# Decoder block: masked self-attention, cross-attention, feed-forward, then one more cross-attention

A Trainium2 kernel in raw Bass, and a series of changes to it. Each change is traced through the code, then its result is given.

The kernel runs 48 units, one per layer and batch row, in slots of four steps, and every engine walks the same list `steps`. The tensor engine computes scores for the maxima `LEAD` slots ahead, then scores shifted by those maxima, then the products with V, while `group_task` projects Q, K and V and runs the feed-forward for groups of four units through the bank `BK_G`. The scalar engine takes exponentials and empties banks, and the vector engine reduces maxima, normalizes and splits Q and K into bf16 parts together with the pool engine. The sync engine stacks those parts into `qst` and `kst` by DMA. Counting semaphores such as `g_evac`, `max_done`, `stacked` and `norm_done` are the only order between engines, and also guard reuse of a buffer on one engine.

## The inputs

The reference program's inputs, by name, type and shape:

~~~text
x: float32 [16, 128, 128]
ctx_1024: float32 [16, 128, 128]
mask_Bx1x1xS2_if1: int32 [16, 1, 1, 128]
mask_Bx1xSxS2_if1: int32 [16, 1, 128, 128]
L0_xattn_sa_wq: float32 [128, 128]
L0_xattn_sa_bq: float32 [128]
L0_xattn_sa_wk: float32 [128, 128]
L0_xattn_sa_bk: float32 [128]
L0_xattn_sa_wv: float32 [128, 128]
L0_xattn_sa_bv: float32 [128]
L0_xattn_sa_wo: float32 [128, 128]
L0_xattn_sa_bo: float32 [128]
L0_xattn_ca_wq: float32 [128, 128]
L0_xattn_ca_bq: float32 [128]
L0_xattn_ca_wk: float32 [128, 128]
L0_xattn_ca_bk: float32 [128]
L0_xattn_ca_wv: float32 [128, 128]
L0_xattn_ca_bv: float32 [128]
L0_xattn_ca_wo: float32 [128, 128]
L0_xattn_ca_bo: float32 [128]
L0_xattn_ffn_w1: float32 [512, 128]
L0_xattn_ffn_b1: float32 [512]
L0_xattn_ffn_w2: float32 [128, 512]
L0_xattn_ffn_b2: float32 [128]
L0_xattn_ln1_g: float32 [128]
L0_xattn_ln1_b: float32 [128]
L0_xattn_ln2_g: float32 [128]
L0_xattn_ln2_b: float32 [128]
L0_xattn_ln3_g: float32 [128]
L0_xattn_ln3_b: float32 [128]
L1_xattn_Wq: float32 [128, 128]
L1_xattn_bq: float32 [128]
L1_xattn_Wk: float32 [128, 128]
L1_xattn_bk: float32 [128]
L1_xattn_Wv: float32 [128, 128]
L1_xattn_bv: float32 [128]
L1_xattn_Wo: float32 [128, 128]
L1_xattn_bo: float32 [128]
L1_xattn_ln_gamma: float32 [128]
L1_xattn_ln_beta: float32 [128]
~~~

## The kernel

This version passes the check below.

~~~python
import concourse.bass as bass
from concourse import mybir
from contextlib import ExitStack
F32 = mybir.dt.float32
BF16 = mybir.dt.bfloat16
I32 = mybir.dt.int32
U32 = mybir.dt.uint32
ALU = mybir.AluOpType
ACT = mybir.ActivationFunctionType
AX = mybir.AxisListType
B, S, D, H, DK, FF = 16, 128, 128, 16, 8, 512
PAIRS = H // 2
LAYERS = 3
GB = 4
GT = GB * S
NG = B // GB
UNITS, GROUPS = LAYERS * B, LAYERS * NG
CH = H // 4
NPROD = 6
Q_PART = [0, 0, 0, 1, 1, 2]
K_PART = [0, 1, 2, 0, 1, 0]
MASK_ROW = 16 * NPROD
MAX_ROW = MASK_ROW + 1
K_SCORES = MAX_ROW
SCALE = float(1.0 / DK ** 0.5)
NEG = -float(2 ** 30)
EPS = 1e-5
STACKS = 3
PROBS = 6
LEAD = 3
WQ, WK, WV, WO, W1, W2 = 0, 3 * D, 6 * D, 9 * D, 12 * D, 12 * D + FF
WCOLS = W2 + FF
VBQ, VBK, VBV, VB1, VG, VB = 0, 3, 6, 9, 13, 16
VCOLS = 19
R_BOSA, R_G, R_B, R_BO = 0, 1, 5, 9
ROWS = 12
BK_S, BK_ST, BK_PV, BK_X, BK_G, BK_Y = 0, 2, 4, 5, 6, 7
def schedule():
    tasks = []
    for g in range(GROUPS):
        s = 4 * g
        tasks += [(s - 8, 2, "K", g), (s - 8, 3, "V", g), (s - 7, 3, "Q", g)]
        if g < NG:
            tasks += [(s - 7, 1, "A", g)]
        else:
            tasks += [(s - 7, 2, "X", g)]
        if g >= 2 * NG:
            tasks += [(s - 9, 0, "FX", g), (s - 9, 1, "H0", g), (s - 9, 2, "H1", g), (s - 9, 3, "H2", g),
                      (s - 8, 0, "H3", g), (s - 8, 1, "F2", g)]
    return sorted(tasks)
def build(nc, x_tok, x_t, ctx_t, mask_k, mask_qk, weights, vectors, rows, k_rows, q_rows, ident_in, out):
    tasks = schedule()
    index = {(kind, g): n for n, (_, _, kind, g) in enumerate(tasks)}
    at = {(slot, step): (kind, g) for slot, step, kind, g in tasks}
    first_slot, last_slot = -8, UNITS + 3
    steps = [(s, i) for s in range(first_slot, last_slot + 1) for i in range(CH)]
    ctx = ExitStack()
    with ctx:
        def sb(name, shape, dt=F32):
            return ctx.enter_context(nc.sbuf_tensor(name, shape, dt))
        def sem(name):
            return ctx.enter_context(nc.semaphore(name))
        w = sb("w", [128, WCOLS])
        vec = sb("vec", [128, VCOLS])
        row = sb("row", [128, ROWS, D])
        ident = sb("ident", [128, 128])
        identb = sb("identb", [128, 128], BF16)
        xt = sb("xt", [128, B * S])
        ct = sb("ct", [128, B * S])
        res = sb("res", [128, B, D])
        norm = sb("norm", [128, B, D])
        rsum = sb("rsum", [128, 2, GB, D])
        stat = sb("stat", [128, GB, 6])
        mv = sb("mv", [128, GB, 2])
        fstat = sb("fstat", [128, GB, 6])
        fmv = sb("fmv", [128, GB, 2])
        rstd = sb("rstd", [128, 2, GB])
        vareps = sb("vareps", [128, 2, GB])
        mhalf = sb("mhalf", [128, GB])
        xg = sb("xg", [128, GT])
        hid = sb("hid", [128, 4, GT])
        qst = [sb(f"qst{n}", [128, PAIRS, GT], BF16) for n in range(STACKS)]
        kst = [sb(f"kst{n}", [128, PAIRS, 2, GT], BF16) for n in range(STACKS)]
        vst = [sb(f"vst{n}", [128, GB, H, 32]) for n in range(STACKS)]
        full = {m: sb(f"full{m}", [128, GT]) for m in "QK"}
        rest = {m: sb(f"rest{m}", [128, GT]) for m in "QK"}
        part = {m: sb(f"part{m}", [128, 3, GT], BF16) for m in "QK"}
        probs = sb("probs", [128, PROBS, 4, S])
        qscale = sb("qscale", [128, GT])
        cscale = sb("cscale", [128, B])
        anyk = sb("anyk", [128, B], BF16)
        anyf = sb("anyf", [128, B])
        mqk = sb("mqk", [128, B, S], BF16)
        mk = sb("mk", [128, B, S], BF16)
        zrow = sb("zrow", [1, GT], BF16)
        negm = sb("negm", [128, LEAD, H])
        nrest = sb("nrest", [128, 2, H])
        nparts = sb("nparts", [128, 2, 3, H], BF16)
        mt = sb("mt", [48, 2, S], BF16)
        o9 = sb("o9", [128, CH, S])
        rec = sb("rec", [128, H])
        onorm = sb("onorm", [128, D])
        onT = sb("onT", [128, S])
        fin = sb("fin", [128, 2, GB, D])
        ps = ctx.enter_context(nc.psum_tensor("ps", [128, 8, 512], F32))
        mqk_in = norm[:, :, :].bitcast(I32)
        mk_in = hid[:, :, :].bitcast(I32).rearrange("p a (b k) -> p (a b) k", k=S)
        ld_w, ld_vec, ld_row, ld_id = sem("ld_w"), sem("ld_vec"), sem("ld_row"), sem("ld_id")
        ld_x, ld_c, ld_res, ld_mqk, ld_mk = sem("ld_x"), sem("ld_c"), sem("ld_res"), sem("ld_mqk"), sem("ld_mk")
        zeroed = [sem(f"zeroed{n}") for n in range(STACKS)]
        ld_rows = [sem(f"ld_rows{n}") for n in range(STACKS)]
        stacked = [sem(f"stacked{n}") for n in range(STACKS)]
        ident_ready, const_ready, masks_ready = sem("ident_ready"), sem("const_ready"), sem("masks_ready")
        mask_step, bias_rows = sem("mask_step"), sem("bias_rows")
        g_ready, g_evac = sem("g_ready"), sem("g_evac")
        s_ready, max_done = sem("s_ready"), sem("max_done")
        nparts_step, nparts_done, mt_ready, mt_evac = sem("nparts_step"), sem("nparts_done"), sem("mt_ready"), sem("mt_evac")
        max_loaded = [sem("max_loaded0"), sem("max_loaded1")]
        st_ready, exp_done, pv_done, o9_evac = sem("st_ready"), sem("exp_done"), sem("pv_done"), sem("o9_evac")
        ox_ready, rec_done, onorm_done, ot_ready, ot_evac = (
            sem("ox_ready"), sem("rec_done"), sem("onorm_done"), sem("ot_ready"), sem("ot_evac"))
        wo_ready, resid_done, stat_done, mv_done = sem("wo_ready"), sem("resid_done"), sem("stat_done"), sem("mv_done")
        fres_done, fstat_done, fmv_done = sem("fres_done"), sem("fstat_done"), sem("fmv_done")
        vareps_done, rstd_done, norm_done, gain_done, res_done = (
            sem("vareps_done"), sem("rstd_done"), sem("norm_done"), sem("gain_done"), sem("res_done"))
        p1 = {m: sem(f"part1_{m}") for m in "QK"}
        r1 = {m: sem(f"rest_{m}") for m in "QK"}
        p2 = {m: sem(f"part2_{m}") for m in "QK"}
        p3 = {m: sem(f"part3_{m}") for m in "QK"}
        fin_ready, stored = sem("fin_ready"), [sem("stored0"), sem("stored1")]
        def dmas_before(g):
            return sum(18 + (1 if mask_dma(o) else 0) for o in range(g % STACKS, g, STACKS))
        def mask_dma(g):
            return NG <= g < 2 * NG or 2 * NG <= g < 2 * NG + STACKS
        def all_stacked(g):
            return 16 * (dmas_before(g) + 18 + (1 if mask_dma(g) else 0))
        def norm_index(layer, g):
            return norm_order.index((layer, g))
        norm_order = []
        for s, i in steps:
            u = s - 3
            if i == 2 and 0 <= u < UNITS and u % 4 == 3:
                norm_order.append((u // B, (u // 4) % NG))
            if i == 0 and at.get((s - 1, 1), ("", 0))[0] == "F2":
                norm_order.append(("F", at[s - 1, 1][1] % NG))
        res_order = [(0, g) for g in range(NG)]
        for layer, g in norm_order:
            if layer != 2:
                res_order.append(({0: 1, 1: "F", "F": 2}[layer], g))
        source = {1: 0, 2: "F"}
        block = ctx.enter_context(nc.Block())
        @block.sync
        def _(sp):
            sp.dma_start(xt[:, :], x_t).then_inc(ld_x, 16)
            sp.dma_start(w[:, :], weights).then_inc(ld_w, 16)
            sp.dma_start(vec[:, :], vectors).then_inc(ld_vec, 16)
            sp.dma_start(ident[:, :], ident_in).then_inc(ld_id, 16)
            sp.dma_start(mqk_in, mask_qk.rearrange("b q k -> q b k")).then_inc(ld_mqk, 16)
            for n in range(STACKS):
                sp.wait_ge(zeroed[n], 2)
                sp.dma_start(kst[n][MASK_ROW:128, :, :, :], k_rows).then_inc(ld_rows[n], 16)
                sp.dma_start(qst[n][MASK_ROW:128, :, :], q_rows).then_inc(ld_rows[n], 16)
                if n == 0:
                    sp.dma_start(res[:, :, :], x_tok.rearrange("b t d -> t b d")).then_inc(ld_res, 16)
                    sp.dma_start(row[:, :, :], rows.partition_broadcast(128)).then_inc(ld_row, 16)
                if n == 1:
                    sp.dma_start(ct[:, :], ctx_t).then_inc(ld_c, 16)
                    sp.dma_start(mk_in, mask_k.partition_broadcast(128)).then_inc(ld_mk, 16)
            def stack_free(g):
                if g >= STACKS:
                    sp.wait_ge(st_ready, 4 * CH * (g - STACKS + 1))
                else:
                    sp.wait_ge(ld_rows[g], 32)
            def stack_k(g, c):
                for a in range(2):
                    sp.dma_start(kst[g % STACKS][16 * c + 8 * a:16 * c + 8 * a + 8, :, a, :],
                                 part["K"][64 * a:64 * a + 64, K_PART[c], :]).then_inc(stacked[g % STACKS], 16)
            def stack_q(g, c):
                sp.dma_start(qst[g % STACKS][16 * c:16 * c + 16, :, :],
                             part["Q"][:, Q_PART[c], :]).then_inc(stacked[g % STACKS], 16)
            for s, i in steps:
                if i == 3 and 0 <= s + 2 < UNITS:
                    u = s + 2
                    g, b = u // 4, u % 4
                    sp.wait_ge(mt_evac, u + 1)
                    sp.dma_start(qst[g % STACKS][MAX_ROW:MAX_ROW + 6, :, b * S:(b + 1) * S],
                                 mt[:, u % 2, :]).then_inc(max_loaded[u % 2], 16)
                if (s + 7) % 4 == 0 and i == 3 or (s + 6) % 4 == 0 and i < 3:
                    g, n = ((s + 7) // 4, 0) if i == 3 else ((s + 6) // 4, i + 1)
                    if 0 <= g < GROUPS and n < 3:
                        if n == 0:
                            stack_free(g)
                            sp.wait_ge(p3["K"], g + 1)
                            if mask_dma(g):
                                src = zrow[0:1, :]
                                if g < 2 * NG:
                                    sp.wait_ge(bias_rows, 1)
                                    src = mk[0:1, :, :].rearrange("p b k -> p (b k)")[:, (g % NG) * GT:(g % NG + 1) * GT]
                                sp.dma_start(kst[g % STACKS][MASK_ROW:MASK_ROW + 1, :, :, :].rearrange("o p a t -> o (p a) t"),
                                             src.unsqueeze(1).to_broadcast([1, 2 * PAIRS, GT])).then_inc(stacked[g % STACKS], 16)
                        stack_k(g, 2 * n)
                        stack_k(g, 2 * n + 1)
                if (s + 5) % 4 == 0 and i < 3:
                    g = (s + 5) // 4
                    if 0 <= g < GROUPS:
                        if i == 0:
                            sp.wait_ge(p3["Q"], g + 1)
                        stack_q(g, 2 * i)
                        stack_q(g, 2 * i + 1)
                if i == 3 and 0 <= s - 3 and s - 3 < UNITS and s - 3 >= 2 * B and (s - 3) % 4 == 3:
                    g = (s - 3 - 2 * B) // 4
                    sp.wait_ge(fin_ready, g + 1)
                    sp.dma_start(out[GB * g:GB * g + GB].rearrange("b t d -> t b d"),
                                 fin[:, g % 2, :, :]).then_inc(stored[g % 2], 16)
            sp.wait_ge(stored[0], 16 * (NG // 2))
            sp.wait_ge(stored[1], 16 * (NG // 2))
        @block.tensor
        def _(pe):
            mm = nc.tensor.matmul
            def scores(u, i):
                g, b, n = u // 4, u % 4, CH * u + i
                q, k, tok = qst[g % STACKS], kst[g % STACKS], slice(b * S, (b + 1) * S)
                if b == 0 and i == 0:
                    pe.wait_ge(stacked[g % STACKS], all_stacked(g))
                    if g < STACKS:
                        pe.wait_ge(ld_rows[g], 32)
                if n >= 2:
                    pe.wait_ge(max_done, n - 1)
                bank = ps[:, BK_S + n % 2, :]
                masked = u < B
                if masked:
                    if n == 0:
                        pe.wait_ge(masks_ready, 1)
                        pe.wait_ge(ident_ready, 1)
                    mm(bank.rearrange("p (h k) -> p h k", h=4), identb[:, :],
                       mqk[:, u, :].unsqueeze(1).to_broadcast([128, 4, S]), start=True, stop=False, skip_group_check=True)
                for j in range(2):
                    p = 2 * i + j
                    last = mm(bank[:, 256 * j:256 * j + 256].rearrange("p (a k) -> p a k", a=2), q[0:K_SCORES, p, tok],
                              k[0:K_SCORES, p, :, tok], start=not masked, stop=True, skip_group_check=True)
                last.then_inc(s_ready, 1)
            def shifted_scores(u, i):
                g, b, n = u // 4, u % 4, CH * u + i
                q, k, tok = qst[g % STACKS], kst[g % STACKS], slice(b * S, (b + 1) * S)
                if i == 0:
                    pe.wait_ge(max_loaded[u % 2], 16 * (u // 2 + 1))
                if n >= 2:
                    pe.wait_ge(exp_done, n - 1)
                bank = ps[:, BK_ST + n % 2, :]
                masked = u < B
                if masked:
                    mm(bank.rearrange("p (h q) -> p h q", h=4), mqk[:, u, :],
                       identb[:, :].unsqueeze(1).to_broadcast([128, 4, S]), start=True, stop=False, skip_group_check=True)
                for c in range(4):
                    p, a = 2 * i + c // 2, c % 2
                    last = mm(bank[:, c * S:(c + 1) * S], k[:, p, a, tok], q[:, p, tok],
                              start=not masked, stop=True, skip_group_check=True)
                last.then_inc(st_ready, 1)
            def values(n):
                u, i = n // CH, n % CH
                g, b = u // 4, u % 4
                pe.wait_ge(exp_done, n + 1)
                if i == 0:
                    if b == 0:
                        pe.wait_ge(g_evac, index["V", g] + 1)
                    if u > 0:
                        pe.wait_ge(o9_evac, u)
                    else:
                        pe.wait_ge(const_ready, 1)
                for c in range(4):
                    last = mm(ps[32 * c:32 * c + 32, BK_PV, i * S:(i + 1) * S], vst[g % STACKS][:, b, 4 * i + c, :],
                              probs[:, n % PROBS, c, :], start=True, stop=True, tile_position=(0, 32 * c))
                last.then_inc(pv_done, 1)
            def transposed_rows(source_rows, g, n):
                pe.wait_ge(norm_done, n + 1)
                for b in range(GB):
                    last = nc.tensor.transpose(ps[:, BK_G, b * S:(b + 1) * S], source_rows[:, GB * (g % NG) + b, :], ident[:, :])
                return last
            def group_task(kind, g):
                layer, gg = g // NG, g % NG
                n = index[kind, g]
                if n > 0:
                    pe.wait_ge(g_evac, n)
                bank = ps[:, BK_G, :]
                ctxs = xt if layer == 0 else ct
                tok = slice(gg * GT, (gg + 1) * GT)
                if kind in "KV" and g == NG:
                    pe.wait_ge(ld_c, 16)
                if kind == "A":
                    pe.wait_ge(mask_step, 2)
                    pe.wait_ge(ident_ready, 1)
                    for b in range(GB):
                        last = mm(bank[:, b * S:(b + 1) * S], anyk[:, GB * gg + b:GB * gg + b + 1].to_broadcast([128, 128]),
                                  identb[:, :], start=True, stop=True)
                elif kind == "K":
                    if g == 0:
                        pe.wait_ge(ld_w, 16)
                        pe.wait_ge(ld_x, 16)
                    last = mm(bank, w[:, WK + layer * D:WK + (layer + 1) * D], ctxs[:, tok], start=True, stop=True)
                elif kind == "V":
                    for b in range(GB):
                        last = mm(bank[:, b * D:(b + 1) * D], ctxs[:, (GB * gg + b) * S:(GB * gg + b + 1) * S],
                                  w[:, WV + layer * D:WV + (layer + 1) * D], start=True, stop=True)
                elif kind == "Q":
                    if layer > 0:
                        pe.wait_ge(g_evac, index["X", g] + 1)
                    src = xt[:, tok] if layer == 0 else xg[:, :]
                    last = mm(bank, w[:, WQ + layer * D:WQ + (layer + 1) * D], src, start=True, stop=True)
                elif kind == "X":
                    last = transposed_rows(norm, g, norm_index(source[layer], gg))
                elif kind == "FX":
                    last = transposed_rows(norm, g, norm_index(1, gg))
                elif kind[0] == "H":
                    j = int(kind[1])
                    pe.wait_ge(g_evac, index["FX", g] + 1)
                    last = mm(bank, w[:, W1 + j * 128:W1 + (j + 1) * 128], xg[:, :], start=True, stop=True)
                else:
                    pe.wait_ge(g_evac, index["H3", g] + 1)
                    for b in range(GB):
                        for j in range(4):
                            last = mm(bank[:, b * D:(b + 1) * D], hid[:, j, b * S:(b + 1) * S],
                                      w[:, W2 + j * D:W2 + (j + 1) * D], start=j == 0, stop=j == 3)
                last.then_inc(g_ready, 1)
            for s, i in steps:
                if 0 <= s + LEAD < UNITS:
                    scores(s + LEAD, i)
                if 0 <= s < UNITS:
                    shifted_scores(s, i)
                n = CH * s + i - 2
                if 0 <= n < CH * UNITS:
                    values(n)
                if i == 2 and 0 <= s + 2 < UNITS:
                    u = s + 2
                    pe.wait_ge(nparts_done, u + 1)
                    if u > 3:
                        pe.wait_ge(onorm_done, u - 3)
                    elif u > 0:
                        pe.wait_ge(mt_evac, u)
                    if u == 0:
                        pe.wait_ge(ident_ready, 1)
                    nc.tensor.transpose(ps[0:48, BK_X, 0:S // 2].bitcast(BF16), nparts[:, u % 2, :, :].rearrange("p n h -> p (n h)"),
                                        identb[:, :]).then_inc(mt_ready, 1)
                if i == 3 and 0 <= s - 1 < UNITS:
                    u = s - 1
                    pe.wait_ge(o9_evac, u + 1)
                    pe.wait_ge(mt_evac, min(u + 4, UNITS))
                    if u == 0:
                        pe.wait_ge(ld_id, 16)
                    for j in range(CH):
                        last = nc.tensor.transpose(ps[:, BK_X, j * S:(j + 1) * S], o9[:, j, :], ident[:, :])
                    last.then_inc(ox_ready, 1)
                if i == 1 and 0 <= s - 2 < UNITS:
                    u = s - 2
                    pe.wait_ge(onorm_done, u + 1)
                    if u > 0:
                        pe.wait_ge(resid_done, u)
                    nc.tensor.transpose(ps[:, BK_Y, 0:S], onorm[:, :], ident[:, :]).then_inc(ot_ready, 1)
                if i == 3 and 0 <= s - 2 < UNITS:
                    u = s - 2
                    layer = u // B
                    pe.wait_ge(ot_evac, u + 1)
                    mm(ps[:, BK_Y, S:2 * S], onT[:, :], w[:, WO + layer * D:WO + (layer + 1) * D],
                       start=True, stop=True).then_inc(wo_ready, 1)
                if (s, i) in at:
                    group_task(*at[s, i])
        @block.scalar
        def _(act):
            def evacuate(kind, g):
                layer, gg, n = g // NG, g % NG, index[kind, g]
                bank = ps[:, BK_G, :]
                if kind in ("Q", "F2"):
                    return
                act.wait_ge(g_ready, n + 1)
                if kind == "A":
                    if g > 0:
                        act.wait_ge(g_evac, index["Q", g - 1] + 1)
                    i_ = nc.scalar.activation(qscale[:, :], bank, ACT.Copy, scale=SCALE)
                elif kind == "K":
                    if g == 0:
                        act.wait_ge(ld_vec, 16)
                    else:
                        act.wait_ge(r1["K"], g)
                    i_ = nc.scalar.activation(full["K"][:, :], bank, ACT.Identity, bias=vec[:, VBK + layer:VBK + layer + 1])
                elif kind == "V":
                    if g >= STACKS:
                        act.wait_ge(pv_done, 4 * CH * (g - STACKS + 1))
                    if g == 0:
                        act.wait_ge(const_ready, 1)
                    i_ = nc.scalar.activation(vst[g % STACKS][:, :, :, 0:DK].rearrange("p b h d -> p (b h) d"),
                                              bank.rearrange("p (n d) -> p n d", d=DK), ACT.Copy)
                elif kind in ("X", "FX"):
                    m = 1 if kind == "FX" else (0 if layer == 1 else 2)
                    i_ = nc.scalar.activation(xg[:, :], bank, ACT.Identity, scale=vec[:, VG + m:VG + m + 1],
                                              bias=vec[:, VB + m:VB + m + 1])
                else:
                    j = int(kind[1])
                    i_ = nc.scalar.activation(hid[:, j, :], bank, ACT.Relu, bias=vec[:, VB1 + j:VB1 + j + 1])
                i_.then_inc(g_evac, 1)
            for s, i in steps:
                if i == 2 and 0 <= s - 1 < UNITS:
                    u = s - 1
                    act.wait_ge(pv_done, CH * (u + 1))
                    if u > 0:
                        act.wait_ge(ox_ready, u)
                    nc.scalar.activation(o9[:, :, :].rearrange("p c q -> p (c q)"), ps[:, BK_PV, :], ACT.Copy).then_inc(o9_evac, 1)
                if 0 <= s < UNITS:
                    n = CH * s + i
                    act.wait_ge(st_ready, n + 1)
                    if n >= PROBS:
                        act.wait_ge(pv_done, n - PROBS + 1)
                    nc.scalar.activation(probs[:, n % PROBS, :, :].rearrange("p h q -> p (h q)"),
                                         ps[:, BK_ST + n % 2, :], ACT.Exp).then_inc(exp_done, 1)
                if (s, i) in at:
                    evacuate(*at[s, i])
                if i == 2 and 0 <= s + 2 < UNITS:
                    u = s + 2
                    act.wait_ge(mt_ready, u + 1)
                    if u >= 2:
                        act.wait_ge(max_loaded[u % 2], 16 * (u // 2))
                    nc.scalar.activation(mt[:, u % 2, :], ps[0:48, BK_X, 0:S // 2].bitcast(BF16), ACT.Copy).then_inc(mt_evac, 1)
                if i == 2 and 0 <= s - 2 < UNITS:
                    u = s - 2
                    act.wait_ge(ot_ready, u + 1)
                    if u > 0:
                        act.wait_ge(wo_ready, u)
                    nc.scalar.activation(onT[:, :], ps[:, BK_Y, 0:S], ACT.Identity,
                                         bias=vec[:, VBV + u // B:VBV + u // B + 1]).then_inc(ot_evac, 1)
        @block.vector
        def _(dve):
            v = nc.vector
            v.memset(kst[0][:, :, :, :].rearrange("p n a t -> p (n a t)").bitcast(U32), 0).then_inc(zeroed[0], 1)
            v.memset(qst[0][:, :, :].rearrange("p n t -> p (n t)").bitcast(U32), 0).then_inc(zeroed[0], 1)
            dve.wait_ge(ld_id, 16)
            v.tensor_copy(identb[:, :], ident[:, :]).then_inc(ident_ready, 1)
            dve.wait_ge(ld_mqk, 16)
            v.tensor_scalar(mqk[:, :, :], mqk_in, 0.0, NEG, ALU.is_equal, ALU.mult).then_inc(masks_ready, 1)
            dve.wait_ge(masks_ready, 1)
            v.tensor_reduce(anyf[:, :], mqk[:, :, :], AX.X, ALU.max).then_inc(mask_step, 1)
            dve.wait_ge(mask_step, 1)
            v.tensor_scalar(anyk[:, :], anyf[:, :], 0.0, None, ALU.is_ge).then_inc(mask_step, 1)
            def key_mask():
                dve.wait_ge(ld_mk, 16)
                v.tensor_scalar(mk[:, :, :], mk_in, 0.0, NEG, ALU.is_equal, ALU.mult).then_inc(bias_rows, 1)
                dve.wait_ge(bias_rows, 1)
                dve.wait_ge(mask_step, 2)
                v.tensor_reduce(anyf[:, :], mk[:, :, :], AX.X, ALU.max).then_inc(mask_step, 1)
                dve.wait_ge(mask_step, 3)
                v.tensor_scalar(cscale[:, :], anyf[:, :], 0.0, SCALE, ALU.is_ge, ALU.mult).then_inc(mask_step, 1)
            def normalize(n, sums, stats, group):
                dve.wait_ge(rstd_done, n + 1)
                for b in range(GB):
                    last = v.tensor_scalar(norm[:, GB * group + b, :], sums[:, b, :], stats[:, b, 0:1],
                                           rstd[:, n % 2, b:b + 1], ALU.subtract, ALU.mult)
                last.then_inc(norm_done, 1)
            def first_part(m, g):
                if m == "K":
                    dve.wait_ge(g_evac, index["K", g] + 1)
                else:
                    dve.wait_ge(g_evac, index["Q", g] + 1)
                if g > 0:
                    dve.wait_ge(stacked[(g - 1) % STACKS], all_stacked(g - 1))
                v.tensor_copy(part[m][:, 0, :], full[m][:, :]).then_inc(p1[m], 1)
            def second_part(m, g):
                dve.wait_ge(r1[m], g + 1)
                v.tensor_copy(part[m][:, 1, :], rest[m][:, :]).then_inc(p2[m], 1)
            for s, i in steps:
                if 0 <= s + LEAD < UNITS:
                    u = s + LEAD
                    n = CH * u + i
                    dve.wait_ge(s_ready, n + 1)
                    if i == 0 and u >= LEAD:
                        dve.wait_ge(nparts_done, u - LEAD + 1)
                    v.tensor_reduce(negm[:, u % LEAD, 4 * i:4 * i + 4], ps[:, BK_S + n % 2, :].rearrange("p (h k) -> p h k", h=4),
                                    AX.X, ALU.max, negate=True).then_inc(max_done, 1)
                u, un = s - 3, s - 2
                if i == 0 and 0 <= u < UNITS:
                    g, b = u // 4, u % 4
                    dve.wait_ge(wo_ready, u + 1)
                    if b == 0:
                        dve.wait_ge(res_done, res_order.index((u // B, g % NG)) + 1)
                        if g > 0:
                            dve.wait_ge(norm_done, norm_index((g - 1) // NG, (g - 1) % NG) + 1)
                    v.tensor_tensor(rsum[:, 0, b, :], ps[:, BK_Y, S:2 * S], res[:, GB * (g % NG) + b, :], ALU.add)\
                        .then_inc(resid_done, 1)
                if i == 0 and 0 <= un < UNITS:
                    view = ps[:, BK_X, :].rearrange("p (h e) -> p h e", e=32)
                    dve.wait_ge(ox_ready, un + 1)
                    v.reciprocal(rec[:, :].unsqueeze(2), view[:, :, DK:DK + 1]).then_inc(rec_done, 1)
                if i == 0 and 0 <= u < UNITS:
                    dve.wait_ge(resid_done, u + 1)
                    v.bn_stats(stat[:, b, :], rsum[:, 0, b, :]).then_inc(stat_done, 1)
                if i == 0 and 0 <= un < UNITS:
                    dve.wait_ge(rec_done, un + 1)
                    if un > 0:
                        dve.wait_ge(ot_ready, un)
                    v.tensor_tensor(onorm[:, :].rearrange("p (h d) -> p h d", d=DK), view[:, :, 0:DK],
                                    rec[:, :].unsqueeze(2).to_broadcast([128, H, DK]), ALU.mult).then_inc(onorm_done, 1)
                if i == 0 and 0 <= u < UNITS:
                    dve.wait_ge(stat_done, u + 1)
                    v.bn_aggr(mv[:, b, :], stat[:, b, :]).then_inc(mv_done, 1)
                if i == 2 and 0 <= s - 3 < UNITS and (s - 3) % 4 == 3:
                    u = s - 3
                    layer, gg = u // B, (u // 4) % NG
                    dve.wait_ge(mv_done, u + 1)
                    if layer == 0 and gg == 0:
                        dve.wait_ge(masks_ready, 1)
                    if layer > 0:
                        before = ("F" if layer == 2 else layer - 1, gg)
                        dve.wait_ge(gain_done, norm_order.index(before) + 2)
                    normalize(norm_index(layer, gg), rsum[:, 0, :, :], mv, gg)
                kind, g = at.get((s, i), ("", 0))
                if kind == "Q":
                    layer = g // NG
                    dve.wait_ge(g_ready, index["Q", g] + 1)
                    if g > 0:
                        dve.wait_ge(r1["Q"], g)
                    bank = ps[:, BK_G, :]
                    bias = vec[:, VBQ + layer:VBQ + layer + 1]
                    if g == 0:
                        dve.wait_ge(ld_vec, 16)
                    if layer == 0:
                        dve.wait_ge(g_evac, index["A", g] + 1)
                        i_ = v.scalar_tensor_tensor(full["Q"][:, :], bank, bias, qscale[:, :], ALU.add, ALU.mult)
                    elif layer == 1:
                        if g == NG:
                            dve.wait_ge(mask_step, 4)
                        i_ = v.scalar_tensor_tensor(
                            full["Q"][:, :].rearrange("p (b t) -> p b t", b=GB), bank.rearrange("p (b t) -> p b t", b=GB), bias,
                            cscale[:, GB * (g % NG):GB * (g % NG) + GB].unsqueeze(2).to_broadcast([128, GB, S]), ALU.add, ALU.mult)
                    else:
                        i_ = v.tensor_scalar(full["Q"][:, :], bank, bias, SCALE, ALU.add, ALU.mult)
                    i_.then_inc(g_evac, 1)
                if kind == "F2":
                    gg, n = g % NG, g - 2 * NG
                    dve.wait_ge(g_ready, index["F2", g] + 1)
                    dve.wait_ge(res_done, res_order.index(("F", gg)) + 1)
                    v.tensor_tensor(rsum[:, 1, :, :].rearrange("p b d -> p (b d)"), ps[:, BK_G, :],
                                    res[:, GB * gg:GB * gg + GB, :].rearrange("p b d -> p (b d)"), ALU.add).then_inc(g_evac, 1)
                    dve.wait_ge(g_evac, index["F2", g] + 1)
                    for b in range(GB):
                        last = v.bn_stats(fstat[:, b, :], rsum[:, 1, b, :])
                    last.then_inc(fstat_done, 1)
                    dve.wait_ge(fstat_done, n + 1)
                    for b in range(GB):
                        last = v.bn_aggr(fmv[:, b, :], fstat[:, b, :])
                    last.then_inc(fmv_done, 1)
                if i == 0 and at.get((s - 1, 1), ("", 0))[0] == "F2":
                    g = at[s - 1, 1][1]
                    dve.wait_ge(gain_done, norm_index(1, g % NG) + 2)
                    dve.wait_ge(fmv_done, g - 2 * NG + 1)
                    normalize(norm_index("F", g % NG), rsum[:, 1, :, :], fmv, g % NG)
                for m, slot, step, do in (("K", 7, 0, first_part), ("K", 7, 2, second_part),
                                          ("Q", 6, 1, first_part), ("Q", 6, 3, second_part)):
                    if i == step and (s + slot) % 4 == 0 and 0 <= (s + slot) // 4 < GROUPS:
                        do(m, (s + slot) // 4)
                if s == -1 and i == 0:
                    key_mask()
        @block.gpsimd
        def _(pool):
            gp = nc.gpsimd
            for n in range(STACKS):
                last = gp.memset(vst[n][:, :, :, DK:32].rearrange("p b h d -> p (b h) d"), 1.0)
                if n == 0:
                    gp.memset(mhalf[:, :], -0.5)
                    gp.memset(zrow[:, :], 0.0)
                if n > 0:
                    gp.memset(kst[n][:, :, :, :].rearrange("p n a t -> p (n a t)").bitcast(U32), 0).then_inc(zeroed[n], 1)
                    gp.memset(qst[n][:, :, :].rearrange("p n t -> p (n t)").bitcast(U32), 0).then_inc(zeroed[n], 1)
            last.then_inc(const_ready, 1)
            def gain_row(j):
                return row[:, R_G + j, :].unsqueeze(1).to_broadcast([128, GB, D])
            def offset_row(j):
                return row[:, R_B + j, :].unsqueeze(1).to_broadcast([128, GB, D])
            pool.wait_ge(ld_row, 16)
            for j in range(3):
                last = gp.tensor_tensor(row[:, R_B + j, :], row[:, R_B + j, :], row[:, R_BO + j, :], ALU.add)
            last.then_inc(gain_done, 1)
            pool.wait_ge(ld_res, 16)
            for g in range(NG):
                gp.tensor_tensor(res[:, GB * g:GB * g + GB, :], res[:, GB * g:GB * g + GB, :],
                                 row[:, R_BOSA, :].unsqueeze(1).to_broadcast([128, GB, D]), ALU.add).then_inc(res_done, 1)
            def deviation(n, stats):
                if n > 1:
                    pool.wait_ge(norm_done, n - 1)
                gp.tensor_scalar(vareps[:, n % 2, :].unsqueeze(2), stats[:, :, 1:2], EPS, None, ALU.add).then_inc(vareps_done, 1)
                pool.wait_ge(vareps_done, n + 1)
                gp.tensor_tensor(rstd[:, n % 2, :], vareps[:, n % 2, :], mhalf[:, :], ALU.pow).then_inc(rstd_done, 1)
            def affine(n, layer, gg):
                j = {0: 0, 1: 1, "F": 2, 2: 3}[layer]
                pool.wait_ge(norm_done, n + 1)
                if layer == 2:
                    dst = fin[:, gg % 2, :, :]
                    if gg >= 2:
                        pool.wait_ge(stored[gg % 2], 16 * (gg // 2))
                else:
                    dst = res[:, GB * gg:GB * gg + GB, :]
                gp.tensor_tensor(dst, norm[:, GB * gg:GB * gg + GB, :], gain_row(j), ALU.mult).then_inc(gain_done, 1)
                pool.wait_ge(gain_done, n + 2)
                gp.tensor_tensor(dst, dst, offset_row(j), ALU.add).then_inc(fin_ready if layer == 2 else res_done, 1)
            for s, i in steps:
                if i == 0 and 0 <= s + 2 < UNITS:
                    u = s + 2
                    heads = negm[:, u % LEAD, :].rearrange("p (n a) -> p a n", a=2)
                    left = nrest[:, u % 2, :].rearrange("p (a n) -> p a n", a=2)
                    pt = [nparts[:, u % 2, n, :].rearrange("p (a n) -> p a n", a=2) for n in range(3)]
                    pool.wait_ge(max_done, CH * (u + 1))
                    if u > 1:
                        pool.wait_ge(mt_ready, u - 1)
                    gp.tensor_copy(pt[0], heads).then_inc(nparts_step, 1)
                    pool.wait_ge(nparts_step, 3 * u + 1)
                    gp.tensor_tensor(left, heads, pt[0], ALU.subtract).then_inc(nparts_step, 1)
                    pool.wait_ge(nparts_step, 3 * u + 2)
                    gp.tensor_copy(pt[1], left).then_inc(nparts_step, 1)
                    pool.wait_ge(nparts_step, 3 * u + 3)
                    gp.tensor_tensor(pt[2], left, pt[1], ALU.subtract).then_inc(nparts_done, 1)
                if i == 0 and 0 <= s - 3 < UNITS and (s - 3) % 4 == 3:
                    u = s - 3
                    pool.wait_ge(mv_done, u + 1)
                    deviation(norm_index(u // B, (u // 4) % NG), mv)
                if i == 2 and at.get((s, 1), ("", 0))[0] == "F2":
                    g = at[s, 1][1]
                    pool.wait_ge(fmv_done, g - 2 * NG + 1)
                    deviation(norm_index("F", g % NG), fmv)
                if i == 2 and 0 <= s - 3 < UNITS and (s - 3) % 4 == 3:
                    u = s - 3
                    affine(norm_index(u // B, (u // 4) % NG), u // B, (u // 4) % NG)
                if i == 0 and at.get((s - 1, 1), ("", 0))[0] == "F2":
                    g = at[s - 1, 1][1]
                    affine(norm_index("F", g % NG), "F", g % NG)
                for m, slot, step in (("K", 7, 0), ("Q", 6, 1)):
                    if i == step and (s + slot) % 4 == 0 and 0 <= (s + slot) // 4 < GROUPS:
                        g = (s + slot) // 4
                        pool.wait_ge(p1[m], g + 1)
                        if g > 0:
                            pool.wait_ge(p2[m], g)
                            pool.wait_ge(p3[m], g)
                        gp.tensor_tensor(rest[m][:, :], full[m][:, :], part[m][:, 0, :], ALU.subtract).then_inc(r1[m], 1)
                for m, slot, step in (("K", 7, 2), ("Q", 6, 3)):
                    if i == step and (s + slot) % 4 == 0 and 0 <= (s + slot) // 4 < GROUPS:
                        g = (s + slot) // 4
                        pool.wait_ge(p2[m], g + 1)
                        gp.tensor_tensor(part[m][:, 2, :], rest[m][:, :], part[m][:, 1, :], ALU.subtract).then_inc(p3[m], 1)
def kernel(**inputs):
    import ml_dtypes as _ml
    import numpy as _np
    import concourse.bacc as _bacc
    from concourse import mybir as _mybir
    from concourse.bass_utils import run_bass_kernel_spmd as _run
    a = {k: _np.asarray(v) for k, v in inputs.items()}
    def to_rows(wt):
        return wt.reshape(PAIRS, 2, DK, D).transpose(3, 1, 2, 0).reshape(D, D)
    def to_col(bias):
        return bias.reshape(PAIRS, 2, DK).transpose(1, 2, 0).reshape(D, 1)
    att = [("L0_xattn_sa_w", "L0_xattn_sa_b"), ("L0_xattn_ca_w", "L0_xattn_ca_b"), ("L1_xattn_W", "L1_xattn_b")]
    weights = _np.concatenate(
        [to_rows(a[wn + "q"]) for wn, _ in att] + [to_rows(a[wn + "k"]) for wn, _ in att]
        + [a[wn + "v"].T for wn, _ in att] + [a[wn + "o"].T for wn, _ in att]
        + [a["L0_xattn_ffn_w1"].T]
        + [a["L0_xattn_ffn_w2"].T.reshape(4, 128, D).transpose(1, 0, 2).reshape(128, FF)], axis=1)
    vectors = _np.concatenate(
        [to_col(a[bn + "q"]) for _, bn in att] + [to_col(a[bn + "k"]) for _, bn in att]
        + [a[bn + "v"].reshape(D, 1) for _, bn in att]
        + [a["L0_xattn_ffn_b1"].reshape(4, 128).T]
        + [a[f"L0_xattn_ln{n}_g"].reshape(D, 1) for n in (1, 2, 3)]
        + [a[f"L0_xattn_ln{n}_b"].reshape(D, 1) for n in (1, 2, 3)], axis=1)
    rows = _np.stack(
        [a["L0_xattn_sa_bo"]] + [a[f"L0_xattn_ln{n}_g"] for n in (1, 2, 3)] + [a["L1_xattn_ln_gamma"]]
        + [a[f"L0_xattn_ln{n}_b"] for n in (1, 2, 3)] + [a["L1_xattn_ln_beta"]]
        + [a["L0_xattn_ca_bo"], a["L0_xattn_ffn_b2"], a["L1_xattn_bo"]])
    k_rows = _np.zeros((32, PAIRS, 2, GT), _ml.bfloat16)
    for n in range(3):
        for h in range(2):
            k_rows[1 + 2 * n + h, :, h, :] = 1
    q_rows = _np.zeros((32, PAIRS, GT), _ml.bfloat16)
    q_rows[0] = 1
    arrays = {
        "x_tok": a["x"], "x_t": a["x"].transpose(2, 0, 1).reshape(D, B * S),
        "ctx_t": a["ctx_1024"].transpose(2, 0, 1).reshape(D, B * S),
        "mask_k": a["mask_Bx1x1xS2_if1"].reshape(B, S), "mask_qk": a["mask_Bx1xSxS2_if1"].reshape(B, S, S),
        "weights": weights, "vectors": vectors, "rows": rows, "k_rows": k_rows, "q_rows": q_rows,
        "ident": _np.eye(128, dtype=_np.float32),
    }
    arrays = {k: _np.ascontiguousarray(v) for k, v in arrays.items()}
    nc = _bacc.Bacc("TRN2", target_bir_lowering=False, num_devices=1)
    args = [nc.dram_tensor("in_" + k, v.shape, _mybir.dt.from_np(v.dtype), kind="ExternalInput").ap() for k, v in arrays.items()]
    args.append(nc.dram_tensor("out_0", (B, S, D), _mybir.dt.float32, kind="ExternalOutput").ap())
    build(nc, *args)
    r = _run(nc, [{"in_" + k: v for k, v in arrays.items()}], core_ids=[0])
    return r.results[0]["out_0"]
~~~

## The check

Each version is built for the chip and then run in the instruction-level simulator with its race detector on. The run must end, and the outputs must be finite and agree with the reference within bounds. A version can fail by a data race (a PSUM bank conflict among them), a semaphore race, a deadlock, NaN or inf, wrong values, a read of memory that it has not written, or a refusal by the build. The simulator fills memory that was never written with NaN and refuses most reads of bytes that still belong to an earlier tile.

## Change 1, to the kernel above

~~~diff
--- before.py
+++ after.py
@@ -52,6 +52,7 @@
     tasks = schedule()
     index = {(kind, g): n for n, (_, _, kind, g) in enumerate(tasks)}
     at = {(slot, step): (kind, g) for slot, step, kind, g in tasks}
+    emptied = {(slot + step // 3, (step + 1) % 4): task for (slot, step), task in at.items()}
     first_slot, last_slot = -8, UNITS + 3
     steps = [(s, i) for s in range(first_slot, last_slot + 1) for i in range(CH)]
     ctx = ExitStack()
@@ -410,8 +411,8 @@
                         act.wait_ge(pv_done, n - PROBS + 1)
                     nc.scalar.activation(probs[:, n % PROBS, :, :].rearrange("p h q -> p (h q)"),
                                          ps[:, BK_ST + n % 2, :], ACT.Exp).then_inc(exp_done, 1)
-                if (s, i) in at:
-                    evacuate(*at[s, i])
+                if (s, i) in emptied:
+                    evacuate(*emptied[s, i])
                 if i == 2 and 0 <= s + 2 < UNITS:
                     u = s + 2
                     act.wait_ge(mt_ready, u + 1)
@@ -472,30 +473,26 @@
                         dve.wait_ge(nparts_done, u - LEAD + 1)
                     v.tensor_reduce(negm[:, u % LEAD, 4 * i:4 * i + 4], ps[:, BK_S + n % 2, :].rearrange("p (h k) -> p h k", h=4),
                                     AX.X, ALU.max, negate=True).then_inc(max_done, 1)
-                u, un = s - 3, s - 2
-                if i == 0 and 0 <= u < UNITS:
+                if i == 0 and 0 <= s - 2 < UNITS:
+                    u = s - 2
+                    view = ps[:, BK_X, :].rearrange("p (h e) -> p h e", e=32)
+                    dve.wait_ge(ox_ready, u + 1)
+                    v.reciprocal(rec[:, :].unsqueeze(2), view[:, :, DK:DK + 1]).then_inc(rec_done, 1)
+                    dve.wait_ge(rec_done, u + 1)
+                    if u > 0:
+                        dve.wait_ge(ot_ready, u)
+                    v.tensor_tensor(onorm[:, :].rearrange("p (h d) -> p h d", d=DK), view[:, :, 0:DK],
+                                    rec[:, :].unsqueeze(2).to_broadcast([128, H, DK]), ALU.mult).then_inc(onorm_done, 1)
+                if i == 0 and 0 <= s - 3 < UNITS:
+                    u = s - 3
                     g, b = u // 4, u % 4
                     dve.wait_ge(wo_ready, u + 1)
                     if b == 0:
                         dve.wait_ge(res_done, res_order.index((u // B, g % NG)) + 1)
-                        if g > 0:
-                            dve.wait_ge(norm_done, norm_index((g - 1) // NG, (g - 1) % NG) + 1)
                     v.tensor_tensor(rsum[:, 0, b, :], ps[:, BK_Y, S:2 * S], res[:, GB * (g % NG) + b, :], ALU.add)\
                         .then_inc(resid_done, 1)
-                if i == 0 and 0 <= un < UNITS:
-                    view = ps[:, BK_X, :].rearrange("p (h e) -> p h e", e=32)
-                    dve.wait_ge(ox_ready, un + 1)
-                    v.reciprocal(rec[:, :].unsqueeze(2), view[:, :, DK:DK + 1]).then_inc(rec_done, 1)
-                if i == 0 and 0 <= u < UNITS:
                     dve.wait_ge(resid_done, u + 1)
                     v.bn_stats(stat[:, b, :], rsum[:, 0, b, :]).then_inc(stat_done, 1)
-                if i == 0 and 0 <= un < UNITS:
-                    dve.wait_ge(rec_done, un + 1)
-                    if un > 0:
-                        dve.wait_ge(ot_ready, un)
-                    v.tensor_tensor(onorm[:, :].rearrange("p (h d) -> p h d", d=DK), view[:, :, 0:DK],
-                                    rec[:, :].unsqueeze(2).to_broadcast([128, H, DK]), ALU.mult).then_inc(onorm_done, 1)
-                if i == 0 and 0 <= u < UNITS:
                     dve.wait_ge(stat_done, u + 1)
                     v.bn_aggr(mv[:, b, :], stat[:, b, :]).then_inc(mv_done, 1)
                 if i == 2 and 0 <= s - 3 < UNITS and (s - 3) % 4 == 3:
@@ -508,7 +505,7 @@
                         before = ("F" if layer == 2 else layer - 1, gg)
                         dve.wait_ge(gain_done, norm_order.index(before) + 2)
                     normalize(norm_index(layer, gg), rsum[:, 0, :, :], mv, gg)
-                kind, g = at.get((s, i), ("", 0))
+                kind, g = emptied.get((s, i), ("", 0))
                 if kind == "Q":
                     layer = g // NG
                     dve.wait_ge(g_ready, index["Q", g] + 1)
~~~

The change moves the scalar and vector engines' emptying of the `BK_G` bank one step later through `emptied`, puts the `reciprocal` and `onorm` work ahead of the residual add, and removes that add's `norm_done` wait. Two things are to be checked: whether every `g_evac` wait can be met with the later steps, and whether `rsum[:, 0]` is rewritten only after `normalize` has read it.

In each step the tensor engine calls `group_task` last, and the scalar engine runs its Exp before `evacuate`. K at step 2 is now emptied at step 3, where V's `pe.wait_ge(g_evac, n)` stands. The Exp ahead of that emptying needs `st_ready` from `shifted_scores`, issued before V's task. X then Q, and each neighbouring pair in the run FX, H0, H1, H2, H3, F2, have the same shape; at step 2 the copy into `o9` also stands ahead, and it needs `pv_done` from step 1 and `ox_ready` from the slot before. F2, at step 1, is emptied by the vector engine at step 2 after a reduce whose scores precede K's task. Q of group g is emptied at slot 4g-6 step 0, before its `first_part` at step 1. Every `g_evac` wait can be met.

Group 0's `normalize` reads `rsum[:, 0]` at slot 6 step 2, and unit 4's add rewrites row 0 at slot 7 step 0. Between them the vector engine queues unit 5's `reciprocal` and waits for `rec_done` 6. The Trainium skill, "PSUM — Partial Sum Buffer", states that VectorE's queue is strict FIFO, so that increment follows the reads. Each group repeats this at slots 4g+6 and 4g+7, up to unit 44 with the `reciprocal` of unit 45.

Verdict: it passes the check.

Result: the version passed the check.

## Change 2, to the kernel above

~~~diff
--- before.py
+++ after.py
@@ -549,8 +549,8 @@
                     dve.wait_ge(gain_done, norm_index(1, g % NG) + 2)
                     dve.wait_ge(fmv_done, g - 2 * NG + 1)
                     normalize(norm_index("F", g % NG), rsum[:, 1, :, :], fmv, g % NG)
-                for m, slot, step, do in (("K", 7, 0, first_part), ("K", 7, 2, second_part),
-                                          ("Q", 6, 1, first_part), ("Q", 6, 3, second_part)):
+                for m, slot, step, do in (("K", 8, 3, first_part), ("K", 7, 1, second_part),
+                                          ("Q", 6, 0, first_part), ("Q", 6, 2, second_part)):
                     if i == step and (s + slot) % 4 == 0 and 0 <= (s + slot) // 4 < GROUPS:
                         do(m, (s + slot) // 4)
                 if s == -1 and i == 0:
~~~

The change makes the vector engine run `first_part` and `second_part` for K and Q one step earlier, while the pool engine's subtractions keep their steps. Two things are to be checked: whether `part` is overwritten only after the previous group's copies counted in `stacked` have landed, and whether each `r1` wait in `second_part` can be met by a pool engine that is not itself waiting on later vector work.

`first_part` for K of group g now runs at slot 4g-8 step 3 and keeps `dve.wait_ge(stacked[(g - 1) % STACKS], all_stacked(g - 1))`. For group 1 that count is 288, the 18 copies of group 0 at 16 each, from `part["K"]` and `part["Q"]` together. The sync engine issues the last of them at slot 4g-9 step 2, after the pool's `p3["Q"]` at slot 4g-10 step 3. `full["K"]` is filled at slot 4g-8 step 2 and `full["Q"]` at slot 4g-7 step 3, each a step before its `first_part`. `part` is overwritten only after its copies have landed.

K's `second_part` waits for `r1` at slot 4g-7 step 1. The pool subtracts at step 0, needing `p1` from slot 4g-8 and, ahead of it, maxima from slot 4g-8 and the `"F"` `norm_done` from step 0.

For Q the pool subtracts at slot 4g-6 step 1, needing `p1` and `mv_done` from step 0. The vector engine's wait stands at step 2, after a `normalize` whose `rstd_done` comes from the pool's step 0. No wait points forward.

Verdict: it passes the check.

Result: the version passed the check.

## Change 3, to the kernel above

~~~diff
--- before.py
+++ after.py
@@ -624,10 +624,10 @@
                 if i == 2 and 0 <= s - 3 < UNITS and (s - 3) % 4 == 3:
                     u = s - 3
                     affine(norm_index(u // B, (u // 4) % NG), u // B, (u // 4) % NG)
-                if i == 0 and at.get((s - 1, 1), ("", 0))[0] == "F2":
-                    g = at[s - 1, 1][1]
+                if i == 3 and at.get((s, 1), ("", 0))[0] == "F2":
+                    g = at[s, 1][1]
                     affine(norm_index("F", g % NG), "F", g % NG)
-                for m, slot, step in (("K", 7, 0), ("Q", 6, 1)):
+                for m, slot, step in (("K", 8, 3), ("Q", 6, 0)):
                     if i == step and (s + slot) % 4 == 0 and 0 <= (s + slot) // 4 < GROUPS:
                         g = (s + slot) // 4
                         pool.wait_ge(p1[m], g + 1)
~~~

The change moves the pool engine's `affine` for `"F"` and its first K and Q subtractions one step earlier, with the vector engine's steps unchanged. Two things are to be checked: whether the vector engine can reach the `norm_done` and `p1` increments without needing later pool work, and whether `rest` is rewritten only after its readers, counted by `p2` and `p3`, have finished.

The pool's `affine` for `"F"` now stands at slot 4g-8 step 3 and waits for the `norm_done` of slot 4g-7 step 0. To get there the vector engine needs `rstd_done` from the pool's slot 4g-8 step 2, the layer-1 `gain_done` from slot 4g-10, and scores. The tensor engine's maxima transpose at slot 4g-8 step 2 uses the `nparts` of step 0. All that pool work is earlier. The K subtraction then waits for `p1["K"]`, which the vector engine issues after that `normalize`, in the pool's own order; its `stacked` wait rests on the `p3["Q"]` of slot 4g-10 step 3.

Q's subtraction at slot 4g-6 step 0 waits for `p1["Q"]` of step 1. The pool has run `deviation` before it, and the vector engine asks for that `rstd_done` only at step 2.

`rest[m]` is read by `second_part`, counted in `p2`, and by the second subtraction, counted in `p3`. For g > 0 the rewrite keeps `pool.wait_ge(p2[m], g)` and `pool.wait_ge(p3[m], g)`, which cover all g earlier groups.

Verdict: it passes the check.

Result: the version passed the check.

## Change 4, on top of change 1

~~~diff
--- before.py
+++ after.py
@@ -52,7 +52,6 @@
     tasks = schedule()
     index = {(kind, g): n for n, (_, _, kind, g) in enumerate(tasks)}
     at = {(slot, step): (kind, g) for slot, step, kind, g in tasks}
-    emptied = {(slot + step // 3, (step + 1) % 4): task for (slot, step), task in at.items()}
     first_slot, last_slot = -8, UNITS + 3
     steps = [(s, i) for s in range(first_slot, last_slot + 1) for i in range(CH)]
     ctx = ExitStack()
@@ -142,8 +141,8 @@
             u = s - 3
             if i == 2 and 0 <= u < UNITS and u % 4 == 3:
                 norm_order.append((u // B, (u // 4) % NG))
-            if i == 0 and at.get((s - 1, 1), ("", 0))[0] == "F2":
-                norm_order.append(("F", at[s - 1, 1][1] % NG))
+            if i == 3 and at.get((s, 1), ("", 0))[0] == "F2":
+                norm_order.append(("F", at[(s, 1)][1] % NG))
         res_order = [(0, g) for g in range(NG)]
         for layer, g in norm_order:
             if layer != 2:
@@ -411,8 +410,8 @@
                         act.wait_ge(pv_done, n - PROBS + 1)
                     nc.scalar.activation(probs[:, n % PROBS, :, :].rearrange("p h q -> p (h q)"),
                                          ps[:, BK_ST + n % 2, :], ACT.Exp).then_inc(exp_done, 1)
-                if (s, i) in emptied:
-                    evacuate(*emptied[s, i])
+                if (s, i) in at:
+                    evacuate(*at[s, i])
                 if i == 2 and 0 <= s + 2 < UNITS:
                     u = s + 2
                     act.wait_ge(mt_ready, u + 1)
@@ -505,7 +504,7 @@
                         before = ("F" if layer == 2 else layer - 1, gg)
                         dve.wait_ge(gain_done, norm_order.index(before) + 2)
                     normalize(norm_index(layer, gg), rsum[:, 0, :, :], mv, gg)
-                kind, g = emptied.get((s, i), ("", 0))
+                kind, g = at.get((s, i), ("", 0))
                 if kind == "Q":
                     layer = g // NG
                     dve.wait_ge(g_ready, index["Q", g] + 1)
@@ -541,13 +540,13 @@
                     for b in range(GB):
                         last = v.bn_aggr(fmv[:, b, :], fstat[:, b, :])
                     last.then_inc(fmv_done, 1)
-                if i == 0 and at.get((s - 1, 1), ("", 0))[0] == "F2":
-                    g = at[s - 1, 1][1]
+                if i == 3 and at.get((s, 1), ("", 0))[0] == "F2":
+                    g = at[s, 1][1]
                     dve.wait_ge(gain_done, norm_index(1, g % NG) + 2)
                     dve.wait_ge(fmv_done, g - 2 * NG + 1)
                     normalize(norm_index("F", g % NG), rsum[:, 1, :, :], fmv, g % NG)
-                for m, slot, step, do in (("K", 7, 0, first_part), ("K", 7, 2, second_part),
-                                          ("Q", 6, 1, first_part), ("Q", 6, 3, second_part)):
+                for m, slot, step, do in (("K", 8, 3, first_part), ("K", 7, 1, second_part),
+                                          ("Q", 6, 0, first_part), ("Q", 6, 2, second_part)):
                     if i == step and (s + slot) % 4 == 0 and 0 <= (s + slot) // 4 < GROUPS:
                         do(m, (s + slot) // 4)
                 if s == -1 and i == 0:
@@ -614,17 +613,17 @@
                     u = s - 3
                     pool.wait_ge(mv_done, u + 1)
                     deviation(norm_index(u // B, (u // 4) % NG), mv)
-                if i == 2 and at.get((s, 1), ("", 0))[0] == "F2":
+                if i == 1 and at.get((s, 1), ("", 0))[0] == "F2":
                     g = at[s, 1][1]
                     pool.wait_ge(fmv_done, g - 2 * NG + 1)
                     deviation(norm_index("F", g % NG), fmv)
                 if i == 2 and 0 <= s - 3 < UNITS and (s - 3) % 4 == 3:
                     u = s - 3
                     affine(norm_index(u // B, (u // 4) % NG), u // B, (u // 4) % NG)
-                if i == 0 and at.get((s - 1, 1), ("", 0))[0] == "F2":
-                    g = at[s - 1, 1][1]
+                if i == 3 and at.get((s, 1), ("", 0))[0] == "F2":
+                    g = at[s, 1][1]
                     affine(norm_index("F", g % NG), "F", g % NG)
-                for m, slot, step in (("K", 7, 0), ("Q", 6, 1)):
+                for m, slot, step in (("K", 8, 3), ("Q", 6, 0)):
                     if i == step and (s + slot) % 4 == 0 and 0 <= (s + slot) // 4 < GROUPS:
                         g = (s + slot) // 4
                         pool.wait_ge(p1[m], g + 1)
@@ -632,7 +631,7 @@
                             pool.wait_ge(p2[m], g)
                             pool.wait_ge(p3[m], g)
                         gp.tensor_tensor(rest[m][:, :], full[m][:, :], part[m][:, 0, :], ALU.subtract).then_inc(r1[m], 1)
-                for m, slot, step in (("K", 7, 2), ("Q", 6, 3)):
+                for m, slot, step in (("K", 7, 1), ("Q", 6, 2)):
                     if i == step and (s + slot) % 4 == 0 and 0 <= (s + slot) // 4 < GROUPS:
                         g = (s + slot) // 4
                         pool.wait_ge(p2[m], g + 1)
~~~

The change returns evacuation to the task's own step and moves the `"F"` deviation, normalization and affine, and the splitting of K and Q into parts, one step earlier on both engines. Two things are to be checked: whether the `rstd_done` and `norm_done` counts match the order of `norm_order`, and whether the `p1`, `r1`, `p2` and `p3` waits form no cycle between the vector and pool engines.

Layer-1 normalizations run at slots 22, 26, 30 and 34, and `"F"` ones at 24, 28, 32 and 36, so `norm_order` gives (1, 0) place 4, ("F", 0) place 5 and (1, 1) place 6. For place 5 the vector engine adds and counts `fmv_done` at slot 24 step 1, the pool runs `deviation` at step 1, `normalize` waits for `rstd_done` 6 at step 3, and `affine` waits for `norm_done` 6 at step 3. Vector and pool engines meet every place in this order, so the counts match.

For K the vector engine gives `p1` at slot 4g-8 step 3, the pool `r1` in that step, the vector engine `p2` at slot 4g-7 step 1, and the pool `p3` there. In slot 4g-8 both engines put the `"F"` work first.

For Q the steps are 0 and 2 of slot 4g-6. At step 0 `bn_aggr` precedes `p1`, and `deviation` precedes `r1`. At step 2 `normalize` precedes `p2`, and `affine` precedes `p3`. Each wait asks for work ahead of the other engine's next wait, so no cycle closes.

Verdict: it passes the check.

Result: the version passed the check.

## Change 5, on top of change 4

~~~diff
--- before.py
+++ after.py
@@ -27,7 +27,6 @@
 EPS = 1e-5
 STACKS = 3
 PROBS = 6
-LEAD = 3
 WQ, WK, WV, WO, W1, W2 = 0, 3 * D, 6 * D, 9 * D, 12 * D, 12 * D + FF
 WCOLS = W2 + FF
 VBQ, VBK, VBV, VB1, VG, VB = 0, 3, 6, 9, 13, 16
@@ -41,7 +40,7 @@
         s = 4 * g
         tasks += [(s - 8, 2, "K", g), (s - 8, 3, "V", g), (s - 7, 3, "Q", g)]
         if g < NG:
-            tasks += [(s - 7, 1, "A", g)]
+            tasks += [(s - 8, 0, "A", g)]
         else:
             tasks += [(s - 7, 2, "X", g)]
         if g >= 2 * NG:
@@ -93,9 +92,9 @@
         mqk = sb("mqk", [128, B, S], BF16)
         mk = sb("mk", [128, B, S], BF16)
         zrow = sb("zrow", [1, GT], BF16)
-        negm = sb("negm", [128, LEAD, H])
+        negm = sb("negm", [128, 2, H])
         nrest = sb("nrest", [128, 2, H])
-        nparts = sb("nparts", [128, 2, 3, H], BF16)
+        nparts = sb("nparts", [128, 3, H], BF16)
         mt = sb("mt", [48, 2, S], BF16)
         o9 = sb("o9", [128, CH, S])
         rec = sb("rec", [128, H])
@@ -179,8 +178,8 @@
                 sp.dma_start(qst[g % STACKS][16 * c:16 * c + 16, :, :],
                              part["Q"][:, Q_PART[c], :]).then_inc(stacked[g % STACKS], 16)
             for s, i in steps:
-                if i == 3 and 0 <= s + 2 < UNITS:
-                    u = s + 2
+                if i == 2 and 0 <= s + 1 < UNITS:
+                    u = s + 1
                     g, b = u // 4, u % 4
                     sp.wait_ge(mt_evac, u + 1)
                     sp.dma_start(qst[g % STACKS][MAX_ROW:MAX_ROW + 6, :, b * S:(b + 1) * S],
@@ -322,28 +321,28 @@
                                       w[:, W2 + j * D:W2 + (j + 1) * D], start=j == 0, stop=j == 3)
                 last.then_inc(g_ready, 1)
             for s, i in steps:
-                if 0 <= s + LEAD < UNITS:
-                    scores(s + LEAD, i)
+                if (s, i) in at:
+                    group_task(*at[s, i])
+                if 0 <= s + 2 < UNITS:
+                    scores(s + 2, i)
                 if 0 <= s < UNITS:
                     shifted_scores(s, i)
                 n = CH * s + i - 2
                 if 0 <= n < CH * UNITS:
                     values(n)
-                if i == 2 and 0 <= s + 2 < UNITS:
-                    u = s + 2
+                if i == 1 and 0 <= s + 1 < UNITS:
+                    u = s + 1
                     pe.wait_ge(nparts_done, u + 1)
-                    if u > 3:
-                        pe.wait_ge(onorm_done, u - 3)
-                    elif u > 0:
-                        pe.wait_ge(mt_evac, u)
+                    if u > 2:
+                        pe.wait_ge(onorm_done, u - 2)
                     if u == 0:
                         pe.wait_ge(ident_ready, 1)
-                    nc.tensor.transpose(ps[0:48, BK_X, 0:S // 2].bitcast(BF16), nparts[:, u % 2, :, :].rearrange("p n h -> p (n h)"),
+                    nc.tensor.transpose(ps[0:48, BK_X, 0:S // 2].bitcast(BF16), nparts[:, :, :].rearrange("p n h -> p (n h)"),
                                         identb[:, :]).then_inc(mt_ready, 1)
                 if i == 3 and 0 <= s - 1 < UNITS:
                     u = s - 1
                     pe.wait_ge(o9_evac, u + 1)
-                    pe.wait_ge(mt_evac, min(u + 4, UNITS))
+                    pe.wait_ge(mt_evac, min(u + 3, UNITS))
                     if u == 0:
                         pe.wait_ge(ld_id, 16)
                     for j in range(CH):
@@ -361,8 +360,6 @@
                     pe.wait_ge(ot_evac, u + 1)
                     mm(ps[:, BK_Y, S:2 * S], onT[:, :], w[:, WO + layer * D:WO + (layer + 1) * D],
                        start=True, stop=True).then_inc(wo_ready, 1)
-                if (s, i) in at:
-                    group_task(*at[s, i])
         @block.scalar
         def _(act):
             def evacuate(kind, g):
@@ -412,8 +409,8 @@
                                          ps[:, BK_ST + n % 2, :], ACT.Exp).then_inc(exp_done, 1)
                 if (s, i) in at:
                     evacuate(*at[s, i])
-                if i == 2 and 0 <= s + 2 < UNITS:
-                    u = s + 2
+                if i == 1 and 0 <= s + 1 < UNITS:
+                    u = s + 1
                     act.wait_ge(mt_ready, u + 1)
                     if u >= 2:
                         act.wait_ge(max_loaded[u % 2], 16 * (u // 2))
@@ -464,13 +461,13 @@
                 dve.wait_ge(r1[m], g + 1)
                 v.tensor_copy(part[m][:, 1, :], rest[m][:, :]).then_inc(p2[m], 1)
             for s, i in steps:
-                if 0 <= s + LEAD < UNITS:
-                    u = s + LEAD
+                if 0 <= s + 2 < UNITS:
+                    u = s + 2
                     n = CH * u + i
                     dve.wait_ge(s_ready, n + 1)
-                    if i == 0 and u >= LEAD:
-                        dve.wait_ge(nparts_done, u - LEAD + 1)
-                    v.tensor_reduce(negm[:, u % LEAD, 4 * i:4 * i + 4], ps[:, BK_S + n % 2, :].rearrange("p (h k) -> p h k", h=4),
+                    if i == 0 and u >= 2:
+                        dve.wait_ge(nparts_done, u - 1)
+                    v.tensor_reduce(negm[:, u % 2, 4 * i:4 * i + 4], ps[:, BK_S + n % 2, :].rearrange("p (h k) -> p h k", h=4),
                                     AX.X, ALU.max, negate=True).then_inc(max_done, 1)
                 if i == 0 and 0 <= s - 2 < UNITS:
                     u = s - 2
@@ -594,14 +591,14 @@
                 pool.wait_ge(gain_done, n + 2)
                 gp.tensor_tensor(dst, dst, offset_row(j), ALU.add).then_inc(fin_ready if layer == 2 else res_done, 1)
             for s, i in steps:
-                if i == 0 and 0 <= s + 2 < UNITS:
-                    u = s + 2
-                    heads = negm[:, u % LEAD, :].rearrange("p (n a) -> p a n", a=2)
+                if i == 0 and 0 <= s + 1 < UNITS:
+                    u = s + 1
+                    heads = negm[:, u % 2, :].rearrange("p (n a) -> p a n", a=2)
                     left = nrest[:, u % 2, :].rearrange("p (a n) -> p a n", a=2)
-                    pt = [nparts[:, u % 2, n, :].rearrange("p (a n) -> p a n", a=2) for n in range(3)]
+                    pt = [nparts[:, n, :].rearrange("p (a n) -> p a n", a=2) for n in range(3)]
                     pool.wait_ge(max_done, CH * (u + 1))
-                    if u > 1:
-                        pool.wait_ge(mt_ready, u - 1)
+                    if u > 0:
+                        pool.wait_ge(mt_ready, u)
                     gp.tensor_copy(pt[0], heads).then_inc(nparts_step, 1)
                     pool.wait_ge(nparts_step, 3 * u + 1)
                     gp.tensor_tensor(left, heads, pt[0], ALU.subtract).then_inc(nparts_step, 1)
~~~

The change computes scores two slots ahead, moves the maxima's path one slot later, keeps one `nparts` buffer and two `negm` rows, and runs `group_task` first in each step. Two things are to be checked: whether the maxima's transpose writes `BK_X` only after the previous contents have been read, and whether `nparts` is rewritten only after the previous unit's transpose has read it.

The maxima of unit u are transposed into `BK_X` at slot u-1 step 1. From u = 3 on, the bank holds the output transposes of unit u-3, written at slot u-2 step 3 and read by `reciprocal` and `onorm` at slot u-1 step 0. `pe.wait_ge(onorm_done, u - 2)` counts units 0 to u-3, exactly those reads. For u = 1 and 2 the bank holds unit u-1's maxima. `shifted_scores(u - 1, 0)` at slot u-1 step 0 has already waited for that unit's `max_loaded`, whose DMA waits for `mt_evac`, so the scalar engine's read is over. The output transposes of unit v wait for `mt_evac` of `min(u + 3, UNITS)`, with v as the code's `u`, which counts through unit v+2 or the last unit, transposed no later than step 1 of that slot.

`nparts` is rewritten by the pool at slot u-1 step 0, after `pool.wait_ge(mt_ready, u)`. That counts transposes 0 to u-1, and the last stands at slot u-2 step 1, so it can be met. `negm[:, u % 2]` is reused after `nparts_done` u-1, which counts through unit u-2.

Verdict: it passes the check.

Result: the version passed the check.

## Change 6, on top of change 1

~~~diff
--- before.py
+++ after.py
@@ -52,7 +52,6 @@
     tasks = schedule()
     index = {(kind, g): n for n, (_, _, kind, g) in enumerate(tasks)}
     at = {(slot, step): (kind, g) for slot, step, kind, g in tasks}
-    emptied = {(slot + step // 3, (step + 1) % 4): task for (slot, step), task in at.items()}
     first_slot, last_slot = -8, UNITS + 3
     steps = [(s, i) for s in range(first_slot, last_slot + 1) for i in range(CH)]
     ctx = ExitStack()
@@ -411,8 +410,8 @@
                         act.wait_ge(pv_done, n - PROBS + 1)
                     nc.scalar.activation(probs[:, n % PROBS, :, :].rearrange("p h q -> p (h q)"),
                                          ps[:, BK_ST + n % 2, :], ACT.Exp).then_inc(exp_done, 1)
-                if (s, i) in emptied:
-                    evacuate(*emptied[s, i])
+                if (s, i) in at:
+                    evacuate(*at[s, i])
                 if i == 2 and 0 <= s + 2 < UNITS:
                     u = s + 2
                     act.wait_ge(mt_ready, u + 1)
@@ -465,13 +464,13 @@
                 dve.wait_ge(r1[m], g + 1)
                 v.tensor_copy(part[m][:, 1, :], rest[m][:, :]).then_inc(p2[m], 1)
             for s, i in steps:
-                if 0 <= s + LEAD < UNITS:
-                    u = s + LEAD
+                if 0 <= s + 2 < UNITS:
+                    u = s + 2
                     n = CH * u + i
                     dve.wait_ge(s_ready, n + 1)
-                    if i == 0 and u >= LEAD:
-                        dve.wait_ge(nparts_done, u - LEAD + 1)
-                    v.tensor_reduce(negm[:, u % LEAD, 4 * i:4 * i + 4], ps[:, BK_S + n % 2, :].rearrange("p (h k) -> p h k", h=4),
+                    if i == 0 and u >= 2:
+                        dve.wait_ge(nparts_done, u - 1)
+                    v.tensor_reduce(negm[:, u % 2, 4 * i:4 * i + 4], ps[:, BK_S + n % 2, :].rearrange("p (h k) -> p h k", h=4),
                                     AX.X, ALU.max, negate=True).then_inc(max_done, 1)
                 if i == 0 and 0 <= s - 2 < UNITS:
                     u = s - 2
@@ -505,7 +504,7 @@
                         before = ("F" if layer == 2 else layer - 1, gg)
                         dve.wait_ge(gain_done, norm_order.index(before) + 2)
                     normalize(norm_index(layer, gg), rsum[:, 0, :, :], mv, gg)
-                kind, g = emptied.get((s, i), ("", 0))
+                kind, g = at.get((s, i), ("", 0))
                 if kind == "Q":
                     layer = g // NG
                     dve.wait_ge(g_ready, index["Q", g] + 1)
~~~

The change returns evacuation to the task's own step and makes the vector engine reduce the scores of unit `s + 2` into `negm[:, u % 2]`, with `LEAD` kept elsewhere. Two things are to be checked: whether the `max_done` waits in `scores` and the vector engine's `g_ready` waits form no cycle, and whether the pool engine's `heads` reads the `negm` row written for its unit.

The tensor engine still calls `scores(s + LEAD, i)`, so unit 0's chunks start at slot -3. Chunk 2, at slot -3 step 2, runs `pe.wait_ge(max_done, n - 1)` and needs `max_done` 1. The vector engine now reduces unit `s + 2`, so the first `max_done` belongs to slot -2 step 0.

Before slot -2 the vector engine meets Q of group 1, again taken from `at`, at slot -3 step 3. The order is K, V, A, Q for group 0 and again for group 1, so `index["Q", 1]` is 7 and the wait is for `g_ready` 8. A of group 1 at slot -3 step 1 brought `g_ready` to 7. The eighth comes from the tensor engine's step 3, behind chunk 2. The circle closes: `max_done` 1 needs `g_ready` 8, which needs `max_done` 1. The scalar engine then stays at `mt_ready` 1 and the sync engine at `mt_evac` 1.

A second fault is that `heads` reads `negm[:, u % LEAD, :]`: unit 2 reads row 2, while the reduce fills row 0. The pool reads it only at slot 0, so the deadlock at slot -3 is met first.

Verdict: it deadlocks.

Result: the version deadlocked.

~~~text
DeadlockException: Deadlock detected!
simulate(): machine quiescent with 48 timeline(s) still parked — deadlock:
  core 0 I-106: parked on SemWait { wait: SyncWait { sync_type: semaphore, id: 130, ant_name: Some("mt_evac"), wait_mode: sem_ge_imm, wait_value: Some(1), wait_reg: None }, receive_overhead_ns: 0 }
  core 0 I-4216: parked on SemWait { wait: SyncWait { sync_type: semaphore, id: 129, ant_name: Some("mt_ready"), wait_mode: sem_ge_imm, wait_value: Some(1), wait_reg: None }, receive_overhead_ns: 8 }
  core 0 I-4218: parked on DeviceAcquire { device: Engine { engine: Activation, component: WAIT_STAGE }, role: OTHER, parts: DeviceParts { mask: 65535, mode: 0 } }
  core 0 I-4220: parked on DeviceAcquire { device: Engine { engine: Activation, component: WAIT_STAGE }, role: OTHER, parts: DeviceParts { mask: 65535, mode: 0 } }
[cut]
~~~
